# Expert-slot phase of the second FFN: low halves of the hidden activations shared between GpSimd and VectorE, with GpSimd's scatter and residual work reordered

A Trainium2 kernel in raw Bass, reviewed for correctness before it was run.

## The reference

~~~python
import numpy as np
import jax
import jax.numpy as jnp
def _softmax(x, axis=-1):
    return jax.nn.softmax(x, axis=axis)
def _gelu(x):
    return jax.nn.gelu(x, approximate=True)
def _silu(x):
    return jax.nn.silu(x)
def _sigmoid(x):
    return jax.nn.sigmoid(x)
def _layernorm(x, axis=-1, eps=1e-05):
    m = jnp.mean(x, axis=axis, keepdims=True)
    v = jnp.var(x, axis=axis, keepdims=True)
    return (x - m) / jnp.sqrt(v + eps)
def _scatter_add(tgt, idx, src, axis=0):
    return tgt.at[idx].add(src)
def _segment_sum(src, seg, n):
    return jax.ops.segment_sum(src, seg, n)
kernel_name = 'mk_adj_ffn_d2_adj_r2_3270ae'
def setup_inputs(seed: int=0):
    np.random.seed(seed)
    _w = jnp.asarray
    def _rec_inputs():
        import jax
        import jax.numpy as jnp
        _gk = jax.random.key(seed)
        x = -0.001003 + 1 * jax.random.normal(jax.random.fold_in(_gk, 1), (2048, 128), jnp.float32)
        _a = jax.random.bernoulli(jax.random.fold_in(_gk, 2), 0.00390625, (2048, 2048))
        _a = jnp.logical_or(_a, jnp.swapaxes(_a, -1, -2))
        _a = jnp.logical_or(_a, jnp.eye(2048, dtype=bool))
        _af = _a.astype(jnp.float32)
        _af = _af * jax.random.uniform(jax.random.fold_in(_gk, 3), (2048, 2048), jnp.float32, 0.05, 0.999999)
        adj = _af
        return (x, adj)
    x, adj = _rec_inputs()
    def _L0_gnn_setup():
        import jax, jax.numpy as jnp
        import numpy as np
        N = 3072
        HID = 128
        T = 350
        DENSITY = 0.05
        key = jax.random.key(seed)
        k1, k2, k3, k4, k5, k6 = jax.random.split(key, 6)
        h = jax.random.normal(k1, (N, HID), dtype=jnp.float32)
        a = jax.random.uniform(k2, (N, N), dtype=jnp.float32)
        mask = jax.random.uniform(k3, (N, N)) < DENSITY
        adj = jnp.where(mask, a, 0.0)
        simlar = jax.random.normal(k4, (N, N), dtype=jnp.float32)
        s = 1.0 / np.sqrt(HID)
        W_proj = jax.random.uniform(k5, (HID, HID), minval=-s, maxval=s, dtype=jnp.float32)
        b_proj = jnp.zeros((HID,), dtype=jnp.float32)
        W_gcn = jax.random.uniform(k6, (HID, HID), minval=-s, maxval=s, dtype=jnp.float32)
        b_gcn = jnp.zeros((HID,), dtype=jnp.float32)
        return {'h': h, 'adj': adj, 'simlar': simlar, 'W_proj': W_proj, 'b_proj': b_proj, 'W_gcn': W_gcn, 'b_gcn': b_gcn}
    _L0_gnn_all = _L0_gnn_setup()
    _L0_gnn_in = {k: v for k, v in _L0_gnn_all.items() if k in ('W_proj', 'b_proj', 'W_gcn', 'b_gcn')}
    del _L0_gnn_all
    def _L0_ffn_setup():
        import jax, jax.numpy as jnp
        import numpy as np
        D_MODEL = 128
        EXPERT_DIM = 256
        NUM_EXPERTS = 8
        TOP_K = 2
        SEQ_LEN = 1024
        BATCH = 2
        key = jax.random.key(seed)
        ks = jax.random.split(key, 8)
        s = 0.02
        x = jax.random.normal(ks[0], (SEQ_LEN, BATCH, D_MODEL), dtype=jnp.float32)
        Wg = jax.random.normal(ks[1], (D_MODEL, NUM_EXPERTS), dtype=jnp.float32) * s
        bg = jax.random.normal(ks[2], (NUM_EXPERTS,), dtype=jnp.float32) * s
        bias = jnp.zeros((NUM_EXPERTS,), dtype=jnp.float32)
        W1 = jax.random.normal(ks[3], (NUM_EXPERTS, D_MODEL, EXPERT_DIM), dtype=jnp.float32) * s
        b1 = jax.random.normal(ks[4], (NUM_EXPERTS, EXPERT_DIM), dtype=jnp.float32) * s
        W2 = jax.random.normal(ks[5], (NUM_EXPERTS, EXPERT_DIM, D_MODEL), dtype=jnp.float32) * s
        b2 = jax.random.normal(ks[6], (NUM_EXPERTS, D_MODEL), dtype=jnp.float32) * s
        return {'x': x, 'Wg': Wg, 'bg': bg, 'bias': bias, 'W1': W1, 'b1': b1, 'W2': W2, 'b2': b2}
    _L0_ffn_all = _L0_ffn_setup()
    _L0_ffn_in = {k: v for k, v in _L0_ffn_all.items() if k in ('Wg', 'bg', 'bias', 'W1', 'b1', 'W2', 'b2')}
    del _L0_ffn_all
    def _L1_gnn_setup():
        import jax, jax.numpy as jnp
        import numpy as np
        N, IN_C, OUT_C = (4096, 128, 128)
        key = jax.random.key(seed)
        k1, k2, k3 = jax.random.split(key, 3)
        x = jax.random.normal(k1, (N, IN_C), dtype=jnp.float32)
        adj = jax.random.uniform(k2, (N, N), dtype=jnp.float32)
        w = jax.random.uniform(k3, (IN_C, OUT_C), dtype=jnp.float32)
        return {'x': x, 'adj': adj, 'w': w}
    _L1_gnn_all = _L1_gnn_setup()
    _L1_gnn_in = {k: v for k, v in _L1_gnn_all.items() if k in ('w',)}
    del _L1_gnn_all
    def _L1_ffn_setup():
        import jax, jax.numpy as jnp
        import numpy as np
        B, T, C = (64, 192, 128)
        NH, NKV = (4, 2)
        HD = C // NH
        NREP = NH // NKV
        NE, TOPK = (8, 2)
        HID = int(8 / 3 * C)
        EPS_RMS = 1e-06
        def _rope_tables(t_len):
            inv_freq = 1.0 / 10000.0 ** (np.arange(0, HD, 2, dtype=np.float32) / HD)
            t = np.arange(t_len, dtype=np.float32)
            freqs = np.outer(t, inv_freq)
            emb = np.concatenate([freqs, freqs], axis=-1)
            return (jnp.asarray(np.cos(emb)), jnp.asarray(np.sin(emb)))
        def _rotate_half(x):
            h = x.shape[-1] // 2
            return jnp.concatenate([-x[..., h:], x[..., :h]], axis=-1)
        def _rmsnorm(v, w):
            return v * jax.lax.rsqrt(jnp.mean(v * v, axis=-1, keepdims=True) + EPS_RMS) * w
        key = jax.random.key(seed)
        ks = jax.random.split(key, 10)
        s = lambda k, shape: jax.random.normal(k, shape, jnp.float32) * 0.02
        return {'x': jax.random.normal(ks[0], (B, T, C), jnp.float32), 'ln1_w': jnp.ones((C,), jnp.float32), 'ln2_w': jnp.ones((C,), jnp.float32), 'wq': s(ks[1], (NH * HD, C)), 'wk': s(ks[2], (NKV * HD, C)), 'wv': s(ks[3], (NKV * HD, C)), 'wo': s(ks[4], (C, C)), 'router_w': s(ks[5], (NE, C)), 'w1': s(ks[6], (NE, HID, C)), 'w2': s(ks[7], (NE, C, HID)), 'w3': s(ks[8], (NE, HID, C))}
    _L1_ffn_all = _L1_ffn_setup()
    _L1_ffn_in = {k: v for k, v in _L1_ffn_all.items() if k in ('ln1_w', 'ln2_w', 'wq', 'wk', 'wv', 'wo', 'router_w', 'w1', 'w2', 'w3')}
    del _L1_ffn_all
    return {'x': x, 'adj': adj, 'L0_gnn_W_proj': _L0_gnn_in['W_proj'], 'L0_gnn_b_proj': _L0_gnn_in['b_proj'], 'L0_gnn_W_gcn': _L0_gnn_in['W_gcn'], 'L0_gnn_b_gcn': _L0_gnn_in['b_gcn'], 'L0_ffn_Wg': _L0_ffn_in['Wg'], 'L0_ffn_bg': _L0_ffn_in['bg'], 'L0_ffn_bias': _L0_ffn_in['bias'], 'L0_ffn_W1': _L0_ffn_in['W1'], 'L0_ffn_b1': _L0_ffn_in['b1'], 'L0_ffn_W2': _L0_ffn_in['W2'], 'L0_ffn_b2': _L0_ffn_in['b2'], 'L1_gnn_w': _L1_gnn_in['w'], 'L1_ffn_ln1_w': _L1_ffn_in['ln1_w'], 'L1_ffn_ln2_w': _L1_ffn_in['ln2_w'], 'L1_ffn_wq': _L1_ffn_in['wq'], 'L1_ffn_wk': _L1_ffn_in['wk'], 'L1_ffn_wv': _L1_ffn_in['wv'], 'L1_ffn_wo': _L1_ffn_in['wo'], 'L1_ffn_router_w': _L1_ffn_in['router_w'], 'L1_ffn_w1': _L1_ffn_in['w1'], 'L1_ffn_w2': _L1_ffn_in['w2'], 'L1_ffn_w3': _L1_ffn_in['w3']}
def reference(x, adj, L0_gnn_W_proj, L0_gnn_b_proj, L0_gnn_W_gcn, L0_gnn_b_gcn, L0_ffn_Wg, L0_ffn_bg, L0_ffn_bias, L0_ffn_W1, L0_ffn_b1, L0_ffn_W2, L0_ffn_b2, L1_gnn_w, L1_ffn_ln1_w, L1_ffn_ln2_w, L1_ffn_wq, L1_ffn_wk, L1_ffn_wv, L1_ffn_wo, L1_ffn_router_w, L1_ffn_w1, L1_ffn_w2, L1_ffn_w3):
    import jax
    import jax.numpy as jnp
    def _L0_gnn_ref(h, adj, simlar, W_proj, b_proj, W_gcn, b_gcn):
        import jax, jax.numpy as jnp
        import numpy as np
        N = 3072
        HID = 128
        T = 350
        DENSITY = 0.05
        sim = jnp.tanh(adj * simlar)
        filt = sim * (adj > 0).astype(sim.dtype)
        vals, idx = jax.lax.top_k(filt, T)
        nnz = jnp.sum(filt != 0, axis=1)
        keep = jnp.arange(T)[None, :] < nnz[:, None]
        rows = jnp.arange(filt.shape[0])[:, None]
        new_adj = jnp.zeros_like(filt).at[rows, idx].set(jnp.where(keep, vals, 0.0))
        h2 = jnp.tanh(h @ W_proj + b_proj)
        feat = jax.nn.relu(new_adj @ (h2 @ W_gcn) + b_gcn)
        return feat
    def _L0_ffn_ref(x, Wg, bg, bias, W1, b1, W2, b2):
        import jax, jax.numpy as jnp
        import numpy as np
        D_MODEL = 128
        EXPERT_DIM = 256
        NUM_EXPERTS = 8
        TOP_K = 2
        SEQ_LEN = 1024
        BATCH = 2
        x_flat = x.reshape(-1, D_MODEL)
        gate_logits = x_flat @ Wg + bg + bias
        topk_vals, topk_idx = jax.lax.top_k(gate_logits, TOP_K)
        topk_w = jax.nn.softmax(topk_vals, axis=-1)
        combine = (jax.nn.one_hot(topk_idx, NUM_EXPERTS, dtype=x.dtype) * topk_w[..., None]).sum(axis=1)
        h = jax.nn.relu(jnp.einsum('td,edh->teh', x_flat, W1) + b1)
        y = jnp.einsum('teh,ehd->ted', h, W2) + b2
        out = jnp.einsum('ted,te->td', y, combine)
        return out.reshape(x.shape)
    def _L1_gnn_ref(x, adj, w):
        import jax, jax.numpy as jnp
        import numpy as np
        N, IN_C, OUT_C = (4096, 128, 128)
        A = adj + jnp.eye(adj.shape[0], dtype=adj.dtype)
        deg = jnp.sum(A, axis=1)
        d_isqrt = jax.lax.rsqrt(deg)
        A_hat = A * d_isqrt[:, None] * d_isqrt[None, :]
        h = jnp.matmul(A_hat, x)
        return jax.nn.elu(jnp.matmul(h, w))
    def _L1_ffn_ref(x, ln1_w, ln2_w, wq, wk, wv, wo, router_w, w1, w2, w3):
        import jax, jax.numpy as jnp
        import numpy as np
        B, T, C = (64, 192, 128)
        NH, NKV = (4, 2)
        HD = C // NH
        NREP = NH // NKV
        NE, TOPK = (8, 2)
        HID = int(8 / 3 * C)
        EPS_RMS = 1e-06
        def _rope_tables(t_len):
            inv_freq = 1.0 / 10000.0 ** (np.arange(0, HD, 2, dtype=np.float32) / HD)
            t = np.arange(t_len, dtype=np.float32)
            freqs = np.outer(t, inv_freq)
            emb = np.concatenate([freqs, freqs], axis=-1)
            return (jnp.asarray(np.cos(emb)), jnp.asarray(np.sin(emb)))
        def _rotate_half(x):
            h = x.shape[-1] // 2
            return jnp.concatenate([-x[..., h:], x[..., :h]], axis=-1)
        def _rmsnorm(v, w):
            return v * jax.lax.rsqrt(jnp.mean(v * v, axis=-1, keepdims=True) + EPS_RMS) * w
        Bx, Tx, Cx = x.shape
        h = _rmsnorm(x, ln1_w)
        q = (h @ wq.T).reshape(Bx, Tx, NH, HD).transpose(0, 2, 1, 3)
        k = (h @ wk.T).reshape(Bx, Tx, NKV, HD).transpose(0, 2, 1, 3)
        v = (h @ wv.T).reshape(Bx, Tx, NKV, HD).transpose(0, 2, 1, 3)
        cos, sin = _rope_tables(Tx)
        cos, sin = (cos[None, None], sin[None, None])
        q = q * cos + _rotate_half(q) * sin
        k = k * cos + _rotate_half(k) * sin
        k = jnp.repeat(k, NREP, axis=1)
        v = jnp.repeat(v, NREP, axis=1)
        scores = jnp.einsum('bhtd,bhsd->bhts', q, k) / jnp.sqrt(jnp.float32(HD))
        causal = jnp.tril(jnp.ones((Tx, Tx), dtype=bool))
        scores = jnp.where(causal[None, None], scores, jnp.float32(-1e+30))
        att = jax.nn.softmax(scores, axis=-1)
        y = jnp.einsum('bhts,bhsd->bhtd', att, v).transpose(0, 2, 1, 3).reshape(Bx, Tx, Cx)
        x = x + y @ wo.T
        flat = _rmsnorm(x, ln2_w).reshape(-1, Cx)
        probs = jax.nn.softmax(flat @ router_w.T, axis=-1)
        tp, ti = jax.lax.top_k(probs, TOPK)
        tp = tp / (jnp.sum(tp, axis=-1, keepdims=True) + 1e-09)
        weights = jnp.sum(tp[..., None] * jax.nn.one_hot(ti, NE, dtype=flat.dtype), axis=1)
        out = jnp.zeros_like(flat)
        for e in range(NE):
            hh = jax.nn.silu(flat @ w1[e].T) * (flat @ w3[e].T)
            out = out + weights[:, e:e + 1] * (hh @ w2[e].T)
        return x + out.reshape(Bx, Tx, Cx)
    x = x + _L0_gnn_ref(_layernorm(x, axis=-1), adj, adj, L0_gnn_W_proj, L0_gnn_b_proj, L0_gnn_W_gcn, L0_gnn_b_gcn)
    x = x + _L0_ffn_ref(_layernorm(x, axis=-1)[None], L0_ffn_Wg, L0_ffn_bg, L0_ffn_bias, L0_ffn_W1, L0_ffn_b1, L0_ffn_W2, L0_ffn_b2)[0]
    x = x + _L1_gnn_ref(_layernorm(x, axis=-1), adj, L1_gnn_w)
    x = x + _L1_ffn_ref(_layernorm(x, axis=-1)[None], L1_ffn_ln1_w, L1_ffn_ln2_w, L1_ffn_wq, L1_ffn_wk, L1_ffn_wv, L1_ffn_wo, L1_ffn_router_w, L1_ffn_w1, L1_ffn_w2, L1_ffn_w3)[0]
    return x
_drawn_inputs = setup_inputs
def setup_inputs(seed=0):
    import zlib
    import numpy as np
    out = dict(_drawn_inputs(seed))
    spreads = {'L0_gnn_b_proj': (0.0, 0.1),
     'L0_gnn_b_gcn': (0.0, 0.1),
     'L0_ffn_bias': (0.0, 0.1),
     'L1_ffn_ln1_w': (1.0, 0.6),
     'L1_ffn_ln2_w': (1.0, 0.6)}
    factors = {'L0_ffn_bg': 7.712,
     'L0_ffn_b1': 8.0,
     'L0_ffn_b2': 2.674,
     'L1_ffn_wq': 8.0,
     'L1_ffn_wk': 8.0,
     'L1_ffn_wv': 8.0,
     'L1_ffn_wo': 8.0,
     'L1_ffn_router_w': 8.0,
     'L1_ffn_w1': 8.0,
     'L1_ffn_w2': 8.0,
     'L1_ffn_w3': 8.0}
    for name, (base, spread) in spreads.items():
        noise = np.random.default_rng([zlib.crc32(name.encode()), seed]).standard_normal(out[name].shape)
        drawn = base * np.exp(spread * noise) if base else spread * noise
        out[name] = jnp.asarray(drawn.astype(out[name].dtype))
    for name, factor in factors.items():
        out[name] = (out[name] * factor).astype(out[name].dtype)
    return out
~~~

## The kernel before

This version passed the check below.

Parts that the change does not touch are left out, as marked.

~~~python
from contextlib import ExitStack
import concourse.bass as bass
from concourse import mybir
F32 = mybir.dt.float32
F16 = mybir.dt.float16
BF16 = mybir.dt.bfloat16
I32 = mybir.dt.int32
ALU = mybir.AluOpType
ACT = mybir.ActivationFunctionType
AX_X = mybir.AxisListType.X
P = 128
T = 2048
D = 128
NT = T // P
CW = 512
NC = T // CW
TPC = CW // P
NEG = -1e30
TOP = 350
LIMIT = TOP
EPS_LN = 1e-5
EPS_RMS = 1e-6
# ... lines 23 to 28 left out
GTS = (TPC, 2 * TPC, TPC)
GROUPS = len(GTS)
EARLY = GTS[0] + GTS[1]
FIRST = (2 * EARLY * P - E1 * (P - 1) + P - 1) // P
SLOTS = (2 * T + E1 * (P - 1)) // P
IDS = ((0, FIRST), (FIRST, SLOTS))
OPEN_END = 2 * EARLY + E1
BLOCKS = E1 * NT
EMPTY_ROWS = 8
RW = D + 2
W13 = 4 * H1
W2C = 2 * 3 * D
NH = 4
NKV = 2
HD = 32
SX = 32.0
SW = 256.0
SH = 8.0
SQ = 8.0
# ... lines 48 to 66 left out
def program(nc, x_in, adj_t, adj_in, w_proj, b_proj, w_gcn, b_gcn, f0_wg, f0_bg, f0_bias, f0_w1, f0_b1,
            f0_w2, f0_b2, g1_w, ln1, ln2, wq, wk, wv, wo, w_router, f1_w1, f1_w2, f1_w3, cos_t, sin_t, out):
    with ExitStack() as ctx:
        def sb(name, shape, dt=F32):
            return ctx.enter_context(nc.sbuf_tensor(name, shape, dt))
        def sem(name):
            return ctx.enter_context(nc.semaphore(name))
        A = sb("A", [P, NT, T])
        x = sb("x", [P, NT, D])
        xn = sb("xn", [P, NT, D])
        G = sb("G", [P, NT, D])
        R = sb("R", [P, 5 * T])
# ... lines 79 to 105 left out
        FB = 3
# ... lines 107 to 109 left out
        ROW_TILES = (xn[:, :, :].rearrange("p t d -> p (t d)"), xT[:, :], h2T)
        EARLY_ROWS = 13
# ... lines 112 to 146 left out
        WQ, WQR, WK, WKR, WV, WR = 0, 128, 256, 320, 384, 448
        o += 456
        A16 = A[:, :, :].bitcast(F16)
        KQ = 3 * HD
# ... lines 151 to 171 left out
        THREE_FROM = 3 * TPC
# ... lines 173 to 195 left out
        WB = len(w13_at)
# ... lines 197 to 199 left out
        ROWS_AT = 2 * NT * RW + 10 * NT * 8
# ... lines 201 to 203 left out
        HOMES = [(15, G_flat), (7, A[:, 4, 2 * CW:]), (7, A[:, 5, 2 * CW:]), (10, R[:, ROWS_AT:])]
        homes = [home[:, RW * n:RW * n + RW] for count, home in HOMES for n in range(count)]
        assert len(homes) == SLOTS and ROWS_AT + 10 * RW <= 4 * T
        XB = 6
        BATCHES = (1, 2, 3, 3, 4, 4, 4, 4, 4, 4, 4, 2)
        ENDS = [sum(BATCHES[:b + 1]) for b in range(len(BATCHES))]
# ... lines 210 to 215 left out
        silu_sb = [A[:, 6 + n, 3 * CW:3 * CW + 3 * P] for n in range(2)]
        g32 = [A[:, 8 + n, 3 * CW:3 * CW + 3 * P] for n in range(2)]
        g16 = [A16[:, 10 + n // 2, 6 * CW + CW * (n % 2):6 * CW + CW * (n % 2) + 3 * P] for n in range(6)]
        x16 = [A16[:, 13, 6 * CW + P * n:6 * CW + P * n + P] for n in range(4)]
        def slot_out(n):
# ... lines 221 to 225 left out
        TE = [gt * E1 for gt in GTS]
# ... lines 227 to 256 left out
        slots_in = nc.dram_tensor("slots_in", ((BLOCKS + 1) * P, RW), F32, kind="Internal").ap()
        slots_out = nc.dram_tensor("slots_out", (2 * T + SLOTS * P, D), F32, kind="Internal").ap()
        w_split = nc.dram_tensor("w_split", (E1, P, W13), F16, kind="Internal").ap()
        ps = ctx.enter_context(nc.psum_tensor("ps", [P, 8, CW], F32))
# ... lines 261 to 371 left out
        s_hh = sem("hidden1_ready")
        s_ghi = sem("hidden1_high")
        s_glo = sem("hidden1_low")
        s_y1 = sem("expert1_output")
        s_made = sem("slot_constants_made")
# ... lines 377 to 382 left out
        AGAIN = 16
# ... lines 384 to 414 left out
                       (3, 2): [("rows", 1), ("rows", 2), ("rank", 0)], (3, 4): [("tr", 1), ("tr", 2)],
                       (3, 5): [("logit", 1), ("logit", 2), ("choose", 1), ("rows2", 1), ("rows2", 2)],
                       (3, 6): [("exp", 1), ("weigh", 1)], (3, 7): [("rank", 1)]}
        units_at = {}
        unit_no = {}
        unit_bank, bank_prev, unit_chunk, last_in = {}, {}, {}, {}
        def number(what, c, bank):
            unit_no[what] = len(unit_no)
            unit_bank[what], bank_prev[what], unit_chunk[what] = bank, last_in.get(bank), c
            last_in[bank] = unit_no[what]
        BANKS = (4, 5, 7)
        for what in max_units(0) + neg_units(0):
            number(what, 0, BANKS[len(unit_no) % 3])
        before_sums = []
        for c in range(NC):
            own = [step for step in steps if step[0] == c]
            todo = max_units(c + 1) if c + 1 < NC else []
            late = 1 if c == 1 else 0
            per_step = -(-len(todo) // (len(own) - 1 - late))
            for turn, step in enumerate(own):
                units = todo[(turn - late) * per_step:(turn + 1 - late) * per_step] if turn >= late else []
                if turn == len(own) - 1 and todo:
                    units = neg_units(c + 1)
                units = before.get((c, turn), []) + units + behind.get((c, turn), []) + chain_units.get((c, turn), [])
                units_at[step] = units
                for what in units:
                    if filled_by_pe(what):
                        number(what, c, BANKS[len(unit_no) % 3] if c < NC - 1 else 4 + len(unit_no) % 2)
            before_sums.append(last_in[7])
        TAIL_BANK = 7
        last_of_steps = len(unit_no)
        for what in (("dt", NC - 1), ("db", NC - 1), ("out", NC - 1), ("tr", NC - 1), ("logit", NC - 1), ("rank", 2)):
            number(what, NC, TAIL_BANK)
        TILES = [slice(0, GTS[0]), slice(GTS[0], EARLY), slice(EARLY, NT)]
        DIRECT = (1, 1, 2)
        pool_steps = []
        for c in range(NC):
            mine = [n for n, step in enumerate(steps) if step[0] == c]
            pool_steps += mine[:-DIRECT[c]] if c < NC - 1 else []
        sum_no = {n: 2 * k for k, n in enumerate(pool_steps)}
        buffer_of = [n % 2 if n < THREE_FROM else n % 3 for n in range(len(steps))]
        last_user = {n: max(m for m in range(n) if buffer_of[m] == buffer_of[n]) for n in range(len(steps))
                     if buffer_of[n] in buffer_of[:n]}
        summed = [sum(2 for n in pool_steps if steps[n][0] <= c) for c in range(NC)]
        H_BANKS = (0, 1, 6, 7)
        CHOSEN, WEIGHED, POSITIONED = 13, 23, 28
        ROUTE_STEPS = (28, 46, 46)
        ROUTE_BASE = (0, 28, 74, 120)
        EXPERTS_KNOWN = (ROUTE_BASE[1] + 37, ROUTE_BASE[2] + 42)
        BLOCKS_KNOWN = (ROUTE_BASE[1] + 41, ROUTE_BASE[3])
        X_BANK, GATE_BANK, UP_BANK, Y_BANK = 6, 0, 2, 4
        def x_bank(n):
            return Y_BANK + 1 - n if n < 2 else X_BANK
        inverse_rows = A[:, 14, 0:CW]
        PREPARE_AT = {(0, 1): 0, (0, 2): 1, (0, 3): 2, (1, 2): 3, (1, 5): 4, (2, 4): 5, (2, 8): 6, (3, 4): 7}
        OUT_FIRST = 5
        ROWS_AHEAD = 6
        LOW_AT = {(0, 1): 0, (0, 2): 1, (1, 0): 2, (1, 2): 3, (1, 5): 4}
        STEP_BOUNDS = (0, 4, 8, CHOSEN, 18, WEIGHED, POSITIONED, 32, 36, 40, 42, 44, ROUTE_STEPS[2])
        STEPS_AT = {2 + n: ends for n, ends in enumerate(zip(STEP_BOUNDS, STEP_BOUNDS[1:]))}
        block = ctx.enter_context(nc.Block())
        first = [(wmat[:, 0, :], w_proj), (wmat[:, 1, :], w_gcn), (cols[:, 0:1], b_proj)]
        small = [
            (wmat[:, 2, :], g1_w), (cols[:, 1:2], b_gcn), (cols[:, 2:3], ln1), (cols[:, 3:4], ln2),
            (wg32[:, :], f0_wg), (gbias[:, 0, :], f0_bg.partition_broadcast(P)),
            (gbias[:, 1, :], f0_bias.partition_broadcast(P)), (b2_sb[:, :], f0_b2),
        ]
        def many_entries(eng):
            eng.wait_ge(s_flag, 1)
            return eng.If(eng.value_load(flag[0:1, 0:1], min_val=0, max_val=1) > 0)
        def pick(chain, dve, n, L, lg):
            eq, key, km = lg[:, 1], lg[:, 2], sm[:, 5]
            value, hot = sm[:, n], lg[:, 3 + n]
            bc = lambda v: v.unsqueeze(2).broadcast_to([P, NT, 8])
            chain(dve.reduce_max(value, L, AX_X))
            chain(dve.tensor_tensor(eq, L, bc(value), ALU.is_equal))
            chain(dve.tensor_tensor(key, eq, rev[:, :, :], ALU.mult))
            chain(dve.reduce_max(km, key, AX_X))
            chain(dve.tensor_tensor(hot, key, bc(km), ALU.is_equal))
            if n == 0:
                chain(dve.scalar_tensor_tensor(out=lg[:, 5], in0=hot, scalar=NEG, in1=L, op0=ALU.mult, op1=ALU.add))
        flat0 = lambda v, s: v[:, s].rearrange("p k d -> p (k d)")
        def combine_weights(chain, eng, w1, w2, lg):
            bc = lambda v: v.unsqueeze(2).broadcast_to([P, NT, 8])
            chain(eng.tensor_tensor(lg[:, 6], lg[:, 3], bc(w1), ALU.mult))
            chain(eng.tensor_tensor(lg[:, 7], lg[:, 4], bc(w2), ALU.mult))
            return eng.tensor_tensor(comb[:, :, :], lg[:, 6], lg[:, 7], ALU.add)
        @block.sync
        def _(sp):
            for g in range(NC):
                w = slice(TPC * g, TPC * g + TPC)
                sp.dma_start(x[:, w, :], x_in[:, w, :]).then_inc(s_x[g], 16)
            def load_rows(i):
                if i < 3:
                    sp.wait_ge((s_tr, s_h2p, s_gp)[i], NC)
                elif i < EARLY_ROWS:
                    sp.wait_ge(s_rs, i - 2)
                elif i == EARLY_ROWS:
                    sp.wait_ge(s_rs, 12)
                sp.dma_start(row_tile(i), adj_in[i]).then_inc(s_row[row_buffer(i)], 16)
            ROWS_BEHIND = {3: (0,), 4: (1,), 6: (2,), 7: (3,), 9: (4,), 10: (5,), 12: (6,), 13: (7,), 15: (8, 9, 10, 11, 12, 13)}
            for j in range(NT):
                sp.dma_start(A[:, j, :], adj_t[j]).then_inc(s_A[j], 16)
                for i in ROWS_BEHIND.get(j, ()):
                    load_rows(i)
            def load_expert0(s, e):
                sp.dma_start(st_w1[:, s, :], f0_w1[bass.ds(e, 1), :, :].rearrange("a p h -> (a p) h")).then_inc(s_ld0[s], 16)
                sp.dma_start(st_w2[:, s, :, :], f0_w2[bass.ds(e, 1), :, :, :].rearrange("a p k d -> (a p) k d")).then_inc(s_ld0[s], 16)
                sp.dma_start(st_b1[:, s, :], f0_b1[bass.ds(e, 1), :, :].rearrange("a p k -> (a p) k")).then_inc(s_ld0[s], 16)
            with many_entries(sp):
                sp.dma_start(a_row, adj_in[0]).then_inc(g_load, 16)
                with sp.Fori(1, NT) as i:
                    sp.wait_ge(g_sq, i)
# ... lines 528 to 653 left out
        def _(pool):
# ... lines 655 to 678 left out
            def split_expert0(s, count, free):
# ... lines 680 to 686 left out
                times(b1s[:, s, :], st_b1[:, s, :], 2)
                pool.tensor_tensor(w1l[:, s], st_w1[:, s], w1h[:, s], ALU.subtract).then_inc(s_w1s, 1)
                chain(times(flat0(w2h, s), flat0(st_w2, s), 1))
                pool.tensor_tensor(w2l[:, s], st_w2[:, s], w2h[:, s], ALU.subtract).then_inc(s_w2, 1)
            split_expert0(1, 1, None)
            pool.wait_ge(s_tr, 2 * NC)
# ... lines 693 to 747 left out
            def low_weights(e):
                pool.wait_ge(s_whi, e + 1)
                h = v13s[:, e % 2].rearrange("p n (m h) -> p n m h", m=2)
                pool.tensor_tensor(h[:, 1], v13[:, e % 2], h[:, 0], ALU.subtract)
                pool.tensor_tensor(w2[:, e, 3 * D:W2C], flat0(v2, e % 2), w2[:, e, 0:3 * D], ALU.subtract).then_inc(s_wlo, 1)
            def clear_sums(c):
                if c:
                    pool.wait_ge(s_od, c)
                for pair in range(2):
                    last = pool.memset(head_sums(c, pair), 0.0)
                last.then_inc(s_zero, 1)
                pool.wait_ge(s_zero, c + 1)
            def add_to_sums(n):
                c, j = steps[n]
                t0 = max(0, P * (j - TPC * c))
                for pair in range(2):
                    pool.wait_ge(s_p, 2 * n + pair + 1)
                    if sum_no[n] >= 2:
                        pool.wait_ge(s_sum, sum_no[n] - 1 + pair)
                    total = head_sums(c, pair)[:, :, t0:CW]
                    pool.tensor_tensor(total, total, probabilities(n, pair)[:, :, t0:CW], ALU.add).then_inc(s_sum, 1)
            def router_root(g):
                w = slice(TPC * g, TPC * g + TPC)
                pool.wait_ge(s_ms, g + 1)
                if g < NC - 1:
                    chain(pool.tensor_tensor(ve[:, w], mv[:, w, 0], mv[:, w, 0], ALU.mult))
                    chain(pool.tensor_tensor(ve[:, w], ve[:, w], mv[:, w, 1], ALU.add))
                    chain(pool.tensor_scalar(ve[:, w], ve[:, w], EPS_RMS, None, ALU.add))
                pool.tensor_tensor(rd[:, w], ve[:, w], neg_half[:, 0:TPC], ALU.pow).then_inc(s_r2, 1)
            def residual(g):
                w = slice(TPC * g, TPC * g + TPC)
                flat = lambda v: v[:, w, :].rearrange("p a d -> p (a d)")
                pool.tensor_tensor(flat(x), flat(x), flat(xn), ALU.add).then_inc(s_x4, 1)
            for g in range(NC - 1):
                rows_root(g)
            chain(pool.tensor_scalar(factor[:, 3:4], cols[:, 3:4], SW, None, ALU.mult))
            pool.wait_ge(s_agg1, NC)
            pool.memset(v2[:, :, 2, :], 0.0).then_inc(s_made, 1)
            for n in pool_steps:
                c, turn = steps[n][0], n - 2 * steps[n][0] * (steps[n][0] + 1)
                if turn == 0:
                    clear_sums(c)
                if (c, turn) == (1, 0):
                    low_weights(LOW_AT[(1, 0)])
                add_to_sums(n)
                if c == 0 and turn == 2:
                    rows_root(NC - 1)
                if turn and (c, turn) in LOW_AT:
                    low_weights(LOW_AT[(c, turn)])
                if (c, turn) == (1, 5):
                    router_root(0)
                if (c, turn) == (1, 2):
                    pool.wait_ge(s_hn, NC)
                    pool.wait_ge(s_kr, NC)
                    for which, rows in enumerate((first_rows, second_rows)):
                        last = pool.iota(rows[:, :, D + 1].bitcast(I32), pattern=[[2 * P, NT]], base=which, channel_multiplier=2)
                    last.then_inc(s_made, 1)
            def scatter_rows(g, t, which):
                late = int(g == GROUPS - 1)
                pool.indirect_dma_start(out=slots_in[:, :],
                                        out_offset=bass.IndirectOffsetOnAxis(ap=pos_i[g][:, GTS[g] * which + t:GTS[g] * which + t + 1], axis=0),
                                        in_=row_of(which, TILES[g].start + t), in_offset=None, bounds_check=BLOCKS * P - 1).then_inc(s_in[late], 16)
            def scatter_output(n):
                g = 0 if n < OPEN_END else 1
                pool.wait_ge(s_yc, n + 1)
                pool.indirect_dma_start(out=slots_out[:, :],
                                        out_offset=bass.IndirectOffsetOnAxis(ap=loaded_target(n) if n < FIRST else target[:, n:n + 1], axis=0),
                                        in_=slot_out(n), in_offset=None,
                                        bounds_check=2 * T + SLOTS * P - 1).then_inc(s_scat[g], 16)
            low_weights(5)
            low_weights(6)
            router_root(1)
            router_root(2)
            pool.wait_ge(s_fn, NC - 1)
            pool.wait_ge(s_empty, AGAIN + 32)
            def scatter_group(g):
                pool.wait_ge(s_route, ROUTE_BASE[g] + POSITIONED)
                for t in range(GTS[g]):
                    for which in range(2):
                        scatter_rows(g, t, which)
            pool.wait_ge(s_fn2, 1)
            scatter_group(0)
            low_weights(7)
            pool.wait_ge(s_fn2, NC - 1)
            scatter_group(1)
            router_root(NC - 1)
            pool.wait_ge(s_fn, NC)
            chain(pool.tensor_copy(second_rows[:, TILES[2], 0:D], first_rows[:, TILES[2], 0:D]))
            for c in range(NC):
                residual(c)
            for n in range(OUT_FIRST):
                scatter_output(n)
            scatter_group(2)
            for n in range(OUT_FIRST, SLOTS):
                scatter_output(n)
        @block.scalar
        def _(act):
            for dst, src in first:
                act.dma_start(dst, src).then_inc(s_first, 16)
            for dst, src in small:
                act.dma_start(dst, src).then_inc(s_small, 16)
            act.wait_ge(s_first, 16 * len(first))
            for g in range(NC):
                act.wait_ge(s_h2p, g + 1)
                act.activation(h2T[:, CW * g:CW * g + CW], ps[:, 4 + g, :], ACT.Tanh, bias=cols[:, 0:1]).then_inc(s_h2, 1)
            def row_sums(i):
                act.wait_ge(s_row[row_buffer(i)], 16 * sum(row_buffer(k) == row_buffer(i) for k in range(i + 1)))
                act.activation(row_tile(i), row_tile(i), ACT.Copy, accum_out=sm[:, 11, i:i + 1]).then_inc(s_rs, 1)
            SUMS_BEHIND = {0: (0,), 1: (1,), 3: (2,), 4: (3,), 6: (4,), 7: (5,), 9: (6,), 11: (7,), 13: (8,), 14: (9,),
                           15: (10, 11, 12)}
            for j in range(NT):
                act.wait_ge(s_sq, j + 1)
                act.activation(fbuf[:, j % FB, :], fbuf[:, j % FB, :], ACT.Tanh).then_inc(s_F, 1)
                for i in SUMS_BEHIND.get(j, ()):
                    row_sums(i)
            def features(done):
                for g in range(NC):
                    act.activation(xT[:, CW * g:CW * g + CW], ps[:, g, :], ACT.Relu, bias=cols[:, 1:2]).then_inc(done, 1)
            act.wait_ge(s_aggp, NT)
            act.wait_ge(s_small, 16 * len(small))
            act.wait_ge(s_rs, EARLY_ROWS)
            features(s_feat)
            row_sums(EARLY_ROWS)
            with many_entries(act):
                with act.Fori(0, NT) as i:
                    act.wait_ge(g_sq, i + 1)
                    act.activation(f_row, f_row, ACT.Tanh).then_inc(g_tanh, 1)
                    for q in range(4):
                        act.wait_ge(g_tr, 4 * i + q + 1)
                        act.wait_ge(g_mm, 4 * i + q + 1)
                        act.activation(rT[:, q % 2, :], ps[:, 6 + q % 2, :], ACT.Copy).then_inc(g_cp, 1)
                act.wait_ge(g_mm, 4 * NT + 2)
                features(g_feat)
            def high_parts(n):
                g = n % NC
                act.wait_ge(s_tr, NC + n + 1)
                act.activation(xh[:, CW * g:CW * g + CW], ps[:, 2 + n % 2, :], ACT.Copy, scale=SX).then_inc(s_xhi, 1)
            act.sem_inc(s_relu, 4)
            def relu(i, gg, k):
                s, u = gg // NC, gg * K0 + k
                act.wait_ge(s_h0, 8 * K0 * i + u + 1)
                act.wait_ge(s_hlo, 8 * K0 * i + u + 1)
                act.wait_ge(s_y0, 8 * i + gg + 1)
                act.activation(h32[:, u % 4, :], ps[:, H_BANKS[u % 4], :], ACT.Relu, bias=b1[:, s, k:k + 1],
                               scale=1.0 / (SX * SW))
                act.activation(hh_hi[:, gg % 4, k, :], ps[:, H_BANKS[u % 4], :], ACT.Relu, bias=b1s[:, s, k:k + 1],
                               scale=SH / (SX * SW)).then_inc(s_relu, 1)
            def bias2_copy(half):
                act.wait_ge(s_cT, half + 1)
# ... lines 897 to 1033 left out
            def high_hidden(n):
                act.wait_ge(s_hh, n + 1)
                if n >= 3:
                    act.wait_ge(s_y1, n - 2)
                act.activation(g16[2 * (n % 3)], g32[n % 2], ACT.Copy).then_inc(s_ghi, 1)
            def copy_output(n):
                act.wait_ge(s_y1, n + 1)
# ... lines 1041 to 1059 left out
        def _(pe):
# ... lines 1061 to 1269 left out
            COLUMNS = {"qa": (WQ, WQR), "qb": (WQR, WK), "ka": (WK, WKR), "kb": (WKR, WV)}
# ... lines 1271 to 1483 left out
            def output1(n):
# ... lines 1485 to 1490 left out
                e = pe.value_load(expert_i[g][0:1, i:i + 1], min_val=0, max_val=E1 - 1)
                pe.wait_ge(s_glo, n + 1)
                if n < 2:
                    pe.wait_ge(s_rmf, last_of_steps)
                else:
                    pe.wait_ge(s_yc, n - 1)
                hi, lo = g16[2 * (n % 3)], g16[2 * (n % 3) + 1]
                i = 0
                for k, (_, r) in enumerate(KS1):
# ... lines 1500 to 1523 left out
        def _(dve):
# ... lines 1525 to 1536 left out
            def normalise(n, g, src, dst):
                dve.wait_ge(s_rstd, n)
                for t in range(TPC * g, TPC * g + TPC):
                    last = dve.tensor_scalar(dst[:, t, :], src[:, t, :], mv[:, t, 0:1], rstd[:, t:t + 1], ALU.subtract, ALU.mult)
                last.then_inc(s_xn, 1)
            for g in range(NC):
# ... lines 1543 to 1574 left out
            with many_entries(dve):
                W = 8
                B = 5
# ... lines 1578 to 1608 left out
            def low_parts(n):
                g = n % NC
                dve.wait_ge(s_xhi, n + 1)
                dve.scalar_tensor_tensor(out=xl[:, CW * g:CW * g + CW], in0=ps[:, 2 + n % 2, :], scalar=SX,
                                         in1=xh[:, CW * g:CW * g + CW], op0=ALU.mult, op1=ALU.subtract).then_inc(s_xlo, 1)
            def low_weights(lo, src, hi):
                dve.scalar_tensor_tensor(out=lo, in0=src, scalar=SW, in1=hi, op0=ALU.mult, op1=ALU.subtract).then_inc(s_w00, 1)
            def split(hi, lo, src, scale):
                chain(dve.tensor_scalar(hi, src, scale, None, ALU.mult))
                return dve.scalar_tensor_tensor(out=lo, in0=src, scalar=scale, in1=hi, op0=ALU.mult, op1=ALU.subtract)
            dve.sem_inc(s_hlo, 4)
            dve.sem_inc(s_add0, 2)
# ... lines 1621 to 1650 left out
            def low(i, gg):
                for k in range(K0):
# ... lines 1653 to 1655 left out
                    dve.scalar_tensor_tensor(out=hh_lo[:, gg % 4, k, :], in0=h32[:, u % 4, :], scalar=SH,
                                             in1=hh_hi[:, gg % 4, k, :], op0=ALU.mult, op1=ALU.subtract).then_inc(s_hlo, 1)
            wcol = sm[:, 9:11, :]
            def weight_column(i, gg, w=slice(0, NT)):
# ... lines 1660 to 1675 left out
            def rows_of_gnn1(g):
                dve.wait_ge(s_rstd, 2 * NC + g + 1)
                for t in range(TPC * g, TPC * g + TPC):
                    last = dve.tensor_scalar(G[:, t, :], x[:, t, :], mv[:, t, 0:1], rd[:, t:t + 1], ALU.subtract, ALU.mult)
                last.then_inc(s_xn, 1)
            def turn(i, first, last):
                for gg in range(2 * NC):
# ... lines 1683 to 1686 left out
                    if first and gg == 1:
                        pick(chain, dve, 1, lg[:, 5], lg)
                        dve.tensor_tensor(sm[:, 2], sm[:, 1], sm[:, 0], ALU.subtract).then_inc(s_diff, 1)
                    if first and gg == 2:
                        dve.wait_ge(s_ediff, 1)
# ... lines 1692 to 1759 left out
            def layer1_rows(c):
# ... lines 1761 to 1763 left out
                for q in range(TPC):
                    t = TPC * c + q
                    last = dve.tensor_scalar(frow[:, c % 2, P * q:P * q + P], x[:, t, :], mv[:, t, 0:1], rd[:, t:t + 1],
                                             ALU.subtract, ALU.mult)
                last.then_inc(s_hn, 1)
                if c == 0:
                    dve.wait_ge(s_empty, AGAIN + 32)
                normalise(3 * NC + c + 1, c, x, xn)
            def low1(c):
                dve.wait_ge(s_thi, c + 1)
                dve.scalar_tensor_tensor(out=tl[:, CW * c:CW * c + CW], in0=ps[:, 3, :], scalar=SX,
                                         in1=th[:, CW * c:CW * c + CW], op0=ALU.mult, op1=ALU.subtract).then_inc(s_tlo, 1)
            def rotate(c, parts, b0, ready, done, high_done, low_done, dst):
                dve.wait_ge(ready, c + 1)
# ... lines 1778 to 1784 left out
                dve.wait_ge(high_done, c + 1)
                dve.tensor_tensor(dst(c, 1), rope[0:parts, b0 + 2, :], dst(c, 0), ALU.subtract).then_inc(low_done, 1)
                dve.wait_ge(low_done, c + 1)
            def rotate_queries(c):
# ... lines 1789 to 1814 left out
            def early_table(step):
                n, m = FIRST, E1
                if step == 28:
                    return dve.tensor_tensor(count, first_row(taken[1]), first_row(region), ALU.subtract)
                if step == 29:
                    return dve.tensor_tensor(grid(E1, EARLY), outer(count, EARLY), inner(filled, E1), ALU.is_gt)
# ... lines 1821 to 1844 left out
                if step == 42:
                    return dve.tensor_tensor(rise[:, 0:E1 - 1], fulls[:, 1:E1], fulls[:, 0:E1 - 1], ALU.subtract)
                if step == 43:
                    return dve.tensor_scalar(region_steps[:, E1:2 * E1 - 1], rise[:, 0:E1 - 1], float(NT - 1), None, ALU.add)
                if step == 44:
                    return dve.tensor_tensor(ends_gap[:, 0:1], fulls[:, 0:1], fulls[:, E1 - 1:E1], ALU.subtract)
                for o in (E1 - 1, 2 * E1 - 1):
                    last = dve.tensor_scalar(region_steps[:, o:o + 1], ends_gap[:, 0:1], -float(NT * (E1 - 1)), None, ALU.add)
                return last
            def late_table(step):
                a, b = IDS[1]
                n, m = b - a, 3 * E1
                if step == 28:
                    return dve.tensor_tensor(count, first_row(taken[2]), first_row(region), ALU.subtract)
                if step == 29:
                    return dve.tensor_tensor(grid(E1, NT), outer(count, NT), inner(touched, E1), ALU.is_gt)
                if step == 30:
                    return dve.reduce_sum(blocks, grid(E1, NT), AX_X)
                if step == 31:
                    return dve.tensor_tensor(fresh, blocks, fulls, ALU.subtract)
                if step == 32:
                    return dve.tensor_scalar(fresh, fresh, -1.0, 0.0, ALU.add, ALU.max)
# ... lines 1867 to 1872 left out
                if step == 36:
                    return dve.scalar_tensor_tensor(out=region_steps[:, 2 * E1:3 * E1 - 1], in0=rise[:, 0:E1 - 1], scalar=float(NT),
                                                    in1=fresh[:, 0:E1 - 1], op0=ALU.add, op1=ALU.subtract)
                if step == 37:
                    return dve.memset(region_steps[:, 3 * E1 - 1:3 * E1], float(2 * BLOCKS))
# ... lines 1878 to 1892 left out
            def route(step, w, n):
                W = w.stop - w.start
# ... lines 1895 to 1907 left out
                elif step == 1:
                    i = dve.tensor_tensor(below, logits, bc(value[0]), ALU.subtract)
                elif step in (2, 8):
                    i = dve.tensor_tensor(eq, logits if step == 2 else rest, bc(value[step // 8]), ALU.is_equal)
# ... lines 1912 to 1949 left out
            def unit(what):
# ... lines 1951 to 1983 left out
                elif what[0] == "tr":
# ... lines 1985 to 1989 left out
                    dve.scalar_tensor_tensor(out=tl[:, CW * c:CW * c + CW], in0=ps[:, bank, :], scalar=SX,
                                             in1=th[:, CW * c:CW * c + CW], op0=ALU.mult, op1=ALU.subtract).then_inc(s_rmf, 1)
                elif what[0] == "w":
                    scaled_product(what[1], bank).then_inc(s_rmf, 1)
# ... lines 1994 to 2001 left out
                elif what[0] == "t":
                    c = what[1]
                    dve.wait_ge(s_thi, c + 1)
                    dve.scalar_tensor_tensor(out=tl[:, CW * c:CW * c + CW], in0=ps[:, bank, :], scalar=SX,
                                             in1=th[:, CW * c:CW * c + CW], op0=ALU.mult, op1=ALU.subtract).then_inc(s_rmf, 1)
                elif what[0] in ("qa", "qb", "ka", "kb"):
                    c = what[1]
# ... lines 2009 to 2019 left out
                elif what[0] in ("qlow", "klow"):
# ... lines 2021 to 2023 left out
                    dve.wait_ge(high_done, c + 1)
                    dve.tensor_tensor(dst(c, 1), rope[0:parts, b0 + 2, :], dst(c, 0), ALU.subtract).then_inc(low_done, 1)
                    dve.wait_ge(low_done, c + 1)
                elif what[0] == "v":
# ... lines 2028 to 2054 left out
                last.then_inc(s_ms, 1)
            def mean_square(g):
                w = slice(TPC * g, TPC * g + TPC)
                dve.wait_ge(s_squares, SQUARES + 1)
                dve.tensor_scalar(ve[:, w], sm[:, 9, w], 1.0 / D, EPS_RMS, ALU.mult, ALU.add).then_inc(s_ms, 1)
            elu_and_statistics(0)
            layer1_rows(0)
            low1(0)
            elu_and_statistics(1)
            rotate_queries(0)
            rotate_keys(0)
            layer1_rows(1)
            low1(1)
            rotate_queries(1)
            elu_and_statistics(2)
            rotate_keys(1)
            for what in max_units(0) + neg_units(0):
                unit(what)
            layer1_rows(2)
            for step in steps:
                for what in units_at[step]:
                    unit(what)
            def hidden(n):
                dve.wait_ge(s_silu, n + 1)
                dve.wait_ge(s_h3, n + 1)
                if n >= 2:
                    dve.wait_ge(s_ghi, n - 1)
                    dve.wait_ge(s_glo, n - 1)
                dve.scalar_tensor_tensor(out=g32[n % 2], in0=ps[:, UP_BANK + n % 2, 0:3 * P], scalar=SH / (SX * SW),
                                         in1=silu_sb[n % 2], op0=ALU.mult, op1=ALU.mult).then_inc(s_hh, 1)
            def low_hidden(n):
                dve.wait_ge(s_ghi, n + 1)
                dve.tensor_tensor(g16[2 * (n % 3) + 1], g32[n % 2], g16[2 * (n % 3)], ALU.subtract).then_inc(s_glo, 1)
            def slot_low(n):
                dve.wait_ge(s_sxh, n + 1)
                if n >= FIRST:
                    dve.tensor_tensor(target[:, n:n + 1], loaded_target(n), spare[:, n:n + 1], ALU.min)
                dve.scalar_tensor_tensor(out=x16[2 * (n % 2) + 1], in0=ps[:, x_bank(n), 0:P], scalar=SX, in1=x16[2 * (n % 2)],
                                         op0=ALU.mult, op1=ALU.subtract).then_inc(s_sxl, 1)
            def add_pairs(c):
                dve.wait_ge(s_pair[c // (NC - 1)], AGAIN + (16 * (NC - 1) if c < NC - 1 else 16))
                dve.wait_ge(s_x4, c + 1)
                y = pair_rows(c).rearrange("p (t n d) -> p t n d", t=TPC, n=2)
                mine = x[:, TPC * c:TPC * c + TPC, :]
                chain(dve.tensor_tensor(mine, y[:, :, 0, :], mine, ALU.add))
                dve.tensor_tensor(mine, y[:, :, 1, :], mine, ALU.add).then_inc(s_fin, 1)
            for what in ("dt", "db", "out"):
                unit((what, NC - 1))
            slot_low(0)
            mean_square(NC - 1)
            router_rows(NC - 1)
            for k in range(SLOTS):
                if k >= 1:
                    hidden(k - 1)
                if k + 1 < SLOTS:
                    slot_low(k + 1)
                if k >= 1:
                    low_hidden(k - 1)
                if k == 1:
                    unit(("tr", NC - 1))
                if k == 2:
                    unit(("logit", NC - 1))
                if k in STEPS_AT:
                    for step in range(*STEPS_AT[k]):
                        route(step, TILES[2], 2)
            hidden(SLOTS - 1)
            low_hidden(SLOTS - 1)
            for c in range(NC):
                add_pairs(c)
_NAMES = ["x_in", "adj_t", "adj_in", "w_proj", "b_proj", "w_gcn", "b_gcn", "f0_wg", "f0_bg", "f0_bias", "f0_w1", "f0_b1",
          "f0_w2", "f0_b2", "g1_w", "ln1", "ln2", "wq", "wk", "wv", "wo", "w_router", "f1_w1", "f1_w2", "f1_w3",
          "cos_t", "sin_t"]
def lay_out(a):
    import numpy as np
    def rows(v):
        return v.reshape(NT, P, -1).transpose(1, 0, 2)
    freq = np.float32(1.0) / np.float32(10000.0) ** (np.arange(0, HD, 2, dtype=np.float32) / HD)
    emb = np.outer(np.arange(T, dtype=np.float32), np.concatenate([freq, freq]))
    col = lambda v: v.reshape(P, 1)
    d = {
        "x_in": rows(a["x"]), "adj_t": a["adj"].T.reshape(NT, P, T), "adj_in": a["adj"].reshape(NT, P, T),
        "w_proj": a["L0_gnn_W_proj"], "b_proj": col(a["L0_gnn_b_proj"]), "w_gcn": a["L0_gnn_W_gcn"],
        "b_gcn": col(a["L0_gnn_b_gcn"]), "f0_wg": a["L0_ffn_Wg"], "f0_bg": a["L0_ffn_bg"], "f0_bias": a["L0_ffn_bias"],
        "f0_w1": a["L0_ffn_W1"], "f0_b1": a["L0_ffn_b1"].reshape(E0, K0, P).transpose(0, 2, 1),
        "f0_w2": a["L0_ffn_W2"].reshape(E0, K0, P, D).transpose(0, 2, 1, 3), "f0_b2": a["L0_ffn_b2"],
        "g1_w": a["L1_gnn_w"], "ln1": col(a["L1_ffn_ln1_w"]), "ln2": col(a["L1_ffn_ln2_w"]),
        "wq": a["L1_ffn_wq"].T, "wk": a["L1_ffn_wk"].T, "wv": a["L1_ffn_wv"].T, "wo": a["L1_ffn_wo"].T,
        "w_router": a["L1_ffn_router_w"].T, "f1_w1": a["L1_ffn_w1"].transpose(0, 2, 1),
        "f1_w2": a["L1_ffn_w2"].transpose(0, 2, 1), "f1_w3": a["L1_ffn_w3"].transpose(0, 2, 1),
        "cos_t": np.cos(emb).T, "sin_t": np.sin(emb).T,
    }
    return {k: np.ascontiguousarray(v) for k, v in d.items()}
def kernel(**inputs):
    import numpy as np
    import concourse.bacc as bacc
    from concourse.bass_utils import run_bass_kernel_spmd
    arrays = lay_out({k: np.asarray(v) for k, v in inputs.items()})
    nc = bacc.Bacc("TRN2", target_bir_lowering=False, num_devices=1)
    args = [nc.dram_tensor(f"in_{n}", arrays[n].shape, mybir.dt.from_np(arrays[n].dtype), kind="ExternalInput").ap()
            for n in _NAMES]
    args.append(nc.dram_tensor("out", (P, NT, D), F32, kind="ExternalOutput").ap())
    program(nc, *args)
    r = run_bass_kernel_spmd(nc, [{f"in_{n}": arrays[n] for n in _NAMES}], core_ids=[0])
    return np.ascontiguousarray(r.results[0]["out"].transpose(1, 0, 2).reshape(T, D))
~~~

## The change

VectorE carries the routing of the last token group while the first expert slots run. The change moves the fp16 low-part subtraction of the first seven slots to GpSimd, which is fairly idle then. GpSimd interleaves those subtractions with the first five output scatters, then scatters the last token group, and only afterwards does the residual adds, which nothing needs until the end. From slot 7 on, VectorE does the subtraction as before.

~~~diff
--- before.py
+++ after.py
@@ -467,8 +467,9 @@
             return Y_BANK + 1 - n if n < 2 else X_BANK
         inverse_rows = A[:, 14, 0:CW]
         PREPARE_AT = {(0, 1): 0, (0, 2): 1, (0, 3): 2, (1, 2): 3, (1, 5): 4, (2, 4): 5, (2, 8): 6, (3, 4): 7}
         OUT_FIRST = 5
+        LOW_ON_POOL = 7
         ROWS_AHEAD = 6
         LOW_AT = {(0, 1): 0, (0, 2): 1, (1, 0): 2, (1, 2): 3, (1, 5): 4}
         STEP_BOUNDS = (0, 4, 8, CHOSEN, 18, WEIGHED, POSITIONED, 32, 36, 40, 42, 44, ROUTE_STEPS[2])
         STEPS_AT = {2 + n: ends for n, ends in enumerate(zip(STEP_BOUNDS, STEP_BOUNDS[1:]))}
@@ -806,8 +807,11 @@
                 late = int(g == GROUPS - 1)
                 pool.indirect_dma_start(out=slots_in[:, :],
                                         out_offset=bass.IndirectOffsetOnAxis(ap=pos_i[g][:, GTS[g] * which + t:GTS[g] * which + t + 1], axis=0),
                                         in_=row_of(which, TILES[g].start + t), in_offset=None, bounds_check=BLOCKS * P - 1).then_inc(s_in[late], 16)
+            def low_hidden(n):
+                pool.wait_ge(s_ghi, n + 1)
+                pool.tensor_tensor(g16[2 * (n % 3) + 1], g32[n % 2], g16[2 * (n % 3)], ALU.subtract).then_inc(s_glo, 1)
             def scatter_output(n):
                 g = 0 if n < OPEN_END else 1
                 pool.wait_ge(s_yc, n + 1)
                 pool.indirect_dma_start(out=slots_out[:, :],
@@ -832,13 +836,15 @@
             scatter_group(1)
             router_root(NC - 1)
             pool.wait_ge(s_fn, NC)
             chain(pool.tensor_copy(second_rows[:, TILES[2], 0:D], first_rows[:, TILES[2], 0:D]))
+            for n in range(LOW_ON_POOL):
+                low_hidden(n)
+                if n >= LOW_ON_POOL - OUT_FIRST:
+                    scatter_output(n - LOW_ON_POOL + OUT_FIRST)
+            scatter_group(2)
             for c in range(NC):
                 residual(c)
-            for n in range(OUT_FIRST):
-                scatter_output(n)
-            scatter_group(2)
             for n in range(OUT_FIRST, SLOTS):
                 scatter_output(n)
         @block.scalar
         def _(act):
@@ -2107,9 +2113,9 @@
                 if k >= 1:
                     hidden(k - 1)
                 if k + 1 < SLOTS:
                     slot_low(k + 1)
-                if k >= 1:
+                if k - 1 >= LOW_ON_POOL:
                     low_hidden(k - 1)
                 if k == 1:
                     unit(("tr", NC - 1))
                 if k == 2:
~~~

## The check

The check is the build for the chip, then a run in the instruction-level simulator with its race detector on. The run must end, and the outputs must be finite and agree with the reference within bounds. The ways it can end:

A. it passes
B. a data race: two accesses to the same memory (SBUF, PSUM or DRAM) that nothing orders, a PSUM bank conflict among them
C. a semaphore race: a wait that different increments can meet, or an increment or clear that is not ordered with a wait and can change what the wait sees
D. deadlock or hang: instructions wait on each other for ever, whether the build finds the cycle, the simulator stops, or the run times out
E. NaN or inf turns up in an output or on the way
F. wrong values: finite, but they differ from the reference by more than the check allows
G. a read of memory that was never written or still holds another tile's data, or an access out of bounds
H. the build refuses the kernel: no space, an operand or instruction that the hardware rules do not allow, or a check of the builder such as low-precision accumulation
I. the chip stops the program with an error

## The review, before the run

**Counts.** `LOW_ON_POOL = 7` gives GpSimd n = 0..6. VectorE's guard `k - 1 >= LOW_ON_POOL` with SLOTS = 39 gives n = 7..37, and the tail call gives 38. That is 39 increments of `s_glo`, one per slot, none doubled or missing. The output scatters are 0..4 and then 5..38, in the old order, so the `s_scat` counts are unchanged.

**Operands.** `g32` is fp32 and `g16` fp16, all in SBUF. GpSimd touches no PSUM, and mixed fp32/fp16 subtraction already runs there in `split_expert0`. Numerics are unchanged.

**RAW on `g32` and `g16` high.** `hidden(n)` raises `s_hh`, ScalarE's `high_hidden(n)` waits for it and raises `s_ghi`, and GpSimd waits `s_ghi >= n + 1`. Both producers are covered.

**WAR on `g16` low.** `high_hidden(n)` waits `s_y1 >= n - 2`, so the matmul of slot n-3 has read the buffer before `s_ghi` lets GpSimd write.

**WAR on `g32`.** `hidden(n)` waits `s_glo >= n - 1`. This is sound while the count means "slots 0..n-2 are finished".

**PSUM.** `x_bank(1)` is bank 4, also the bank of `output1(0)`. `s_glo` = 1 now comes from GpSimd, but `hidden(0)` follows `slot_low(1)` on VectorE, so bank 4 has been read by then.

**Deadlock.** Once GpSimd reaches `scatter_output(n-2)` it has finished low parts 0..n. Output n-2 needs only `s_glo >= n - 1`. `hidden(n+2)` can still run, since it needs n + 1, so the pipeline feeding that output is not blocked. `scatter_group(2)` needs `s_route` at 74 + 28 = 102, reached at the end of VectorE's k = 7. That trip starts with `hidden(6)`, which needs `s_glo >= 5`. No cycle appears in the visible code.

**Residual.** It still follows `pool.wait_ge(s_fn, NC)`, and `add_pairs` waits for `s_x4`. A hidden `s_x4` wait in `copy_output` would now deadlock, but nothing shown suggests one.

**Least trusted: the handover of `s_glo` between engines at slots 6 and 7.** Increments 1..7 now come from GpSimd and 8..39 from VectorE. A threshold of 7 identifies slot 6 only if VectorE's first increment follows GpSimd's last.

VectorE at k = 8 runs `hidden(7)`, `slot_low(9)`, `low_hidden(7)`.
- `hidden(7)` waits `s_glo >= 6`, which covers slots 0..5 only.
- `low_hidden(7)` waits `s_ghi >= 8`. Its producer `high_hidden(7)` needs `s_hh >= 8` and `s_y1 >= 5`, which means output 4 and hence `s_glo >= 5`.
- None of these waits includes GpSimd's `low_hidden(6)`. That instruction also sits behind `scatter_output(3)`, with its `s_yc >= 4` wait and descriptor work.

So VectorE may raise `s_glo` from 6 to 7 while slot 6 is unfinished. Two waits can then pass on the wrong increment:
- TensorE's `pe.wait_ge(s_glo, n + 1)` for n = 6 would read the low half of slot 6 too early.
- VectorE's own `hidden(8)`, waiting `s_glo >= 7`, would overwrite `g32[0]` while GpSimd may still read it.

In the old version every increment came from one in-order engine, so the count was unambiguous.

One thing could close the gap. `slot_low(9)` depends on TensorE's transpose for slot 9. If TensorE issues `output1(6)` before that transpose, the 7th increment is forced first. That loop is not shown. Three `g16` buffers suggest outputs trail the gate/up matmuls by two slots, which would put `output1(6)` after that transpose. Normal timing would likely keep the increments in order, so the values may be right while the race detector still objects.

Chances: A 30%, B 7%, C 50%, D 6%, E 1%, F 3%, G 1%, H 1%, I 1%.

Forecast: C.

## The result

The version failed with a semaphore race.

~~~text
SemaphoreRace: DVE (I-11328) increments semaphore 242:hidden1_low from 7 to 8 and is not ordered after PE (I-6801)'s wait for it >= 7, which can be met by Pool (I-2026) (incremented it to 7) and also by this update: on hardware the wait may pass after either.
~~~

## The repair

A later version passed the same check. Against the failing version:

~~~diff
--- before.py
+++ after.py
@@ -2084,18 +2084,20 @@
                 dve.wait_ge(s_silu, n + 1)
                 dve.wait_ge(s_h3, n + 1)
                 if n >= 2:
                     dve.wait_ge(s_ghi, n - 1)
                     dve.wait_ge(s_glo, n - 1)
                 dve.scalar_tensor_tensor(out=g32[n % 2], in0=ps[:, UP_BANK + n % 2, 0:3 * P], scalar=SH / (SX * SW),
                                          in1=silu_sb[n % 2], op0=ALU.mult, op1=ALU.mult).then_inc(s_hh, 1)
             def low_hidden(n):
                 dve.wait_ge(s_ghi, n + 1)
+                if n == LOW_ON_POOL:
+                    dve.wait_ge(s_glo, LOW_ON_POOL)
                 dve.tensor_tensor(g16[2 * (n % 3) + 1], g32[n % 2], g16[2 * (n % 3)], ALU.subtract).then_inc(s_glo, 1)
             def slot_low(n):
                 dve.wait_ge(s_sxh, n + 1)
                 if n >= FIRST:
                     dve.tensor_tensor(target[:, n:n + 1], loaded_target(n), spare[:, n:n + 1], ALU.min)
                 dve.scalar_tensor_tensor(out=x16[2 * (n % 2) + 1], in0=ps[:, x_bank(n), 0:P], scalar=SX, in1=x16[2 * (n % 2)],
                                          op0=ALU.mult, op1=ALU.subtract).then_inc(s_sxl, 1)
             def add_pairs(c):
                 dve.wait_ge(s_pair[c // (NC - 1)], AGAIN + (16 * (NC - 1) if c < NC - 1 else 16))
~~~

## Why

The fault is one counter, `s_glo` (`hidden1_low` in the message), raised by two engines with no ordering where one takes over from the other. GpSimd's new `low_hidden(n)` ends in `.then_inc(s_glo, 1)` for n = 0..6. VectorE's guard `if k - 1 >= LOW_ON_POOL:` gives it n = 7..37, and the tail call gives 38. The waits still read the count as a slot number, which held while VectorE alone raised it in slot order.

**The instructions.** GpSimd makes exactly seven increments, so the one that reached 7 is `low_hidden(6)`. VectorE's first increment is `low_hidden(7)`, at k = 8, and it took the count from 7 to 8. The only TensorE wait on this semaphore that is printed is `pe.wait_ge(s_glo, n + 1)`, so a wait for 7 is `output1(6)`.

**Why nothing orders them.** VectorE's path to `low_hidden(7)` passes these waits at k = 8:
- `hidden(7)` waits `s_glo >= 6` and `s_ghi >= 6`, besides `s_silu` and `s_h3`.
- `slot_low(9)` waits `s_sxh >= 10`.
- `low_hidden(7)` waits `s_ghi >= 8`. That increment comes from `high_hidden(7)`, which needs `s_hh >= 8` and `s_y1 >= 5`, meaning output 4.

The printed waits force only six `s_glo` increments. None of their thresholds asks for GpSimd's `low_hidden(6)`, and the message shows that none needs TensorE to have passed its wait for slot 6. Meanwhile `low_hidden(6)` sits behind `scatter_output(3)` in GpSimd's program.

The count can therefore go from 6 to 7 by VectorE's increment. TensorE's wait for slot 6 could then pass while the low half of slot 6 is unwritten or half written. In the run GpSimd got there first, so the values were in order. The tool objects because the same wait "can be met by Pool (I-2026) (incremented it to 7) and also by this update".

VectorE's own `dve.wait_ge(s_glo, n - 1)` has the same weakness at n = 8. It waits for 7 before writing `g32[0]`, which GpSimd's `low_hidden(6)` reads. The message does not name this one.

**The repair.** It is two lines in VectorE's `low_hidden`: `if n == LOW_ON_POOL:` and `dve.wait_ge(s_glo, LOW_ON_POOL)`. VectorE has made no increment before them, so only GpSimd's seven can meet this wait. Every VectorE increment now follows all seven of GpSimd's, and a count of 7 again means that slots 0..6 are finished.

This also closes the `g32[0]` case, since `hidden(8)` follows that wait in VectorE's order. It is a cure: it adds the missing order and does not merely satisfy the detector. There is nothing else in the repair's diff, and the version with it passed.

The reordering of `scatter_group(2)` and `residual` stayed as it was in the passing version, so it was not the fault.

**Not settled.** How TensorE's loop interleaves `output1(6)` with the work for slots 7 to 9 is not printed. The message shows that it does not supply the order. No run shows the increments actually arriving in the wrong order.

## On a chip

It could do harm: if VectorE's increment came before GpSimd's seventh, TensorE could multiply with a stale or partly written low half for slot 6, and `hidden(8)` could overwrite `g32[0]` while GpSimd still reads it, giving wrong numbers without an error. This rests on the code's waits and on the Trainium skill, "Trainium Architecture — The Big Picture", which says that the engines run in parallel and synchronise only through semaphores. The simulated run had the increments in the right order, and no chip run is shown.

## The review in hindsight

The review was right in letter and place. The deciding step was: "A threshold of 7 identifies slot 6 only if VectorE's first increment follows GpSimd's last", followed by listing the `s_glo` and `s_ghi` thresholds that VectorE passes at k = 8 and finding none that includes `low_hidden(6)`.

It also foresaw the form of the result: "Normal timing would likely keep the increments in order, so the values may be right while the race detector still objects". The message shows the increments in that order, with GpSimd making the seventh and VectorE the eighth; no output values are shown.

The one way out it left open, that TensorE issues `output1(6)` before the transpose for slot 9, depended on a loop not printed. The tool's message closes it. The line on `g32` made its safety conditional on the count meaning "slots 0..n-2 are finished", and the review later showed where that condition breaks. No real flaw stands out.

## What to carry to other kernels

When the first trips of a loop move to another engine while the increments stay on one semaphore, a count no longer names a trip unless the second engine's first increment follows the first engine's last. Check the handover with numbers: list every wait the second engine passes before its first increment, and see whether together they force the full count from the first. If they do not, the order is missing; here a single wait for that full count before the first increment supplied it. A run whose increments arrive in the right order does not prove that they are ordered.
